# A change to a kernel

A Trainium2 kernel in raw Bass. Each change is traced through the code before it is run; then its result is given, and at the end why.

## The inputs

From the reference program:

~~~python
kernel_name = 'mk_flamingo_gated_d1_seqx_r8_84c938'
~~~

The reference program's inputs, by name, type and shape:

~~~text
x: float32 [32, 128, 128]
ctx_1024: float32 [32, 128, 128]
g_xattn: float32 [1]
g_ffn: float32 [1]
L0_xattn_W_qkv: float32 [128, 384]
L0_xattn_b_qkv: float32 [384]
L0_xattn_W_out: float32 [128, 128]
L0_xattn_b_out: float32 [128]
L0_ffn_Wg: float32 [128, 8]
L0_ffn_W1: float32 [8, 128, 512]
L0_ffn_b1: float32 [8, 512]
L0_ffn_W2: float32 [8, 512, 128]
L0_ffn_b2: float32 [8, 128]
~~~

## The kernel

This version passes the check below. Parts that the changes do not touch are left out, as marked.

~~~python
from contextlib import ExitStack
import concourse.bass as bass
from concourse import mybir
F32 = mybir.dt.float32
BF16 = mybir.dt.bfloat16
U32 = mybir.dt.uint32
ALU = mybir.AluOpType
ACT = mybir.ActivationFunctionType
AX = mybir.AxisListType
P = 128
GB = 4
BODY = 8
# ... lines 13 to 15 left out
REC = 2 * P + 2
def flamingo_kernel(nc, x, ctx_in, g_xattn, g_ffn, w_qkv, b_qkv, w_out, b_out, wg, w1, b1, w2, b2, consts, out):
    B, L, D = x.shape
    E, _, F = w1.shape
    T = B * L
    CAP = -(-T // E)
    HEADS = 16
    HD = D // HEADS
    HV = 32
    SCALE = float(HD) ** -0.5
    NG = B // GB
    GT = GB * L
    SLOTS = len(Q_PARTS)
    KR = SLOTS * HD
    KM = KR + 2
    FC = F // P
    ET = CAP // P
    NONE = 2 * T
# ... lines 34 to 36 left out
    with ExitStack() as ctx:
        def sb(name, shape, dt=F32):
            return ctx.enter_context(nc.sbuf_tensor(name, shape, dt))
        def ps(name):
            return ctx.enter_context(nc.psum_tensor(name, [P, 2, 512], F32))
        def sem(name):
            return ctx.enter_context(nc.semaphore(name))
        def sem2(name):
            return [sem(name + "0"), sem(name + "1")]
        rec_dram = nc.dram_tensor("rec_dram", (T, REC), F32).ap()
        S = ps("S")
        TS = ps("TS")
        O = ps("O")
        X = ps("X")
        cst = sb("cst", [P, 2 * P + GB * E + B])
        ident = cst[:, 0:P]
        iota = cst[:, 2 * P:2 * P + GB * E].rearrange("p (k e) -> p k e", e=E)
        token_code = cst[:, 2 * P + GB * E:]
# ... lines 55 to 63 left out
        wout = sb("wout", [P, D])
        wout_g = sb("wout_g", [P, D])
        bout = sb("bout", [P, D])
        bout_g = sb("bout_g", [P, D])
# ... lines 68 to 76 stand in the diff
        cT = [sb(f"cT{i}", [P, GT]) for i in range(2)]
        xn = sb("xn", [P, GB, D])
# ... lines 79 to 85 stand in the diff
        qp = [sb(f"qp{i}", [P, HEADS, GT], BF16) for i in range(2)]
        kp = [sb(f"kp{i}", [P, HEADS, GT], BF16) for i in range(2)]
        vals = [sb(f"vals{i}", [P, GB, HEADS, HV]) for i in range(2)]
        ones_row = sb("ones_row", [2 * HEADS, GT], BF16)
# ... lines 90 to 92 left out
        mrow = [sb(f"mrow{i}", [2 * HEADS, P], BF16) for i in range(2)]
        prob = [sb(f"prob{i}", [P, HEADS * L]) for i in range(2)]
        rl = sb("rl", [P, HEADS])
        on = [sb(f"on{i}", [P, D]) for i in range(2)]
# ... lines 97 to 103 stand in the diff
        lmax = sb("lmax", [P, GB])
        ldif = sb("ldif", [P, GB, E])
        lexp = sb("lexp", [P, GB, E])
        lsum = sb("lsum", [P, GB])
        cand = sb("cand", [P, GB, E])
        choice = sb("choice", [P, GB])
        mask = sb("mask", [P, GB, E], BF16)
        seen = sb("seen", [P, E], BF16)
        seen_g = sb("seen_g", [P, E])
        at_e = sb("at_e", [P, GB, E])
        loc = sb("loc", [P, GB])
        over = sb("over", [P, GB])
        base = sb("base", [P, GB])
# ... lines 117 to 125 stand in the diff
        yb = sb("yb", [P, CAP])
        gate2 = [sb(f"gate2_{i}", [P, ET]) for i in range(2)]
        tok = [sb(f"tok{i}", [P, ET], U32) for i in range(2)]
        fin = [sb(f"fin{i}", [P, ET, D]) for i in range(2)]
        s_cst, s_wqkv, s_bias, s_late = sem("s_cst"), sem("s_wqkv"), sem("s_bias"), sem("s_late")
        s_zero, s_vset, s_tanh, s_pset = sem("s_zero"), sem("s_vset"), sem("s_tanh"), sem("s_pset")
        x_in = [sem(f"x_in{i}") for i in range(3)]
        c_in, q_in, k_in, m_in = sem2("c_in"), sem2("q_in"), sem2("k_in"), sem2("m_in")
        x1_out, sent = sem("x1_out"), sem2("sent")
        p_cT, p_xT, p_q, p_k, p_v = sem("p_cT"), sem("p_xT"), sem("p_q"), sem("p_k"), sem("p_v")
        g_zero = sem("g_zero")
        v_ones, g_vals = sem("v_ones"), sem("g_vals")
        p_back, a_O, s_ones = sem("p_back"), sem("a_O"), sem("s_ones")
        p_S, p_m, p_T, p_O, p_oT, p_at = sem("p_S"), sem("p_m"), sem("p_T"), sem("p_O"), sem("p_oT"), sem("p_at")
# ... lines 140 to 154 stand in the diff
        x_v = x.rearrange("b p d -> p b d")
        out_v = out.rearrange("b p d -> p b d")
        out_rows = out.rearrange("b p d -> (b p) d")
        ctx_v = ctx_in.rearrange("b p d -> p b d")
        rec_v = rec_dram.rearrange("(e t p) c -> e p t c", t=ET, p=P)
        def per_batch(v, r, per=1):
            return v if r is None else r * (per * BODY) + v
        def per_group(v, r, per=1):
            return v if r is None else r * (per * BODY // GB) + v
        def is_batch(n):
            return 0 <= n < B
        def is_group(g):
            return 0 <= g < NG
        BATCH_TASKS = ("m", "at", "back", "oT")
        def x_tasks(c):
# ... lines 170 to 173 left out
            bank0 = [("m", c - 1), ("at", c - 5), second]
# ... lines 175 to 177 left out
        before = {}
# ... lines 179 to 191 left out
        def run_steps(step_fn, eng):
            for c in range(FIRST, LOOP0):
                step_fn(c, None)
            with eng.Fori(0, (LOOP1 - LOOP0) // BODY) as r:
# ... lines 196 to 201 left out
        def _(sp):
            sp.dma_start(x_sb[:, 0:GB, :], x_v[:, 0:GB, :]).then_inc(x_in[0], 16)
            sp.dma_start(cst[:], consts).then_inc(s_cst, 16)
            sp.dma_start(wqkv[:], w_qkv).then_inc(s_wqkv, 16)
            for i in range(2):
                sp.dma_start(bqk[:, i:i + 1], b_qkv[i * D:(i + 1) * D].rearrange("(h d o) -> d h o", d=HD, o=1),
                             allow_slow_non_contiguous=True).then_inc(s_bias, 16)
            sp.dma_start(gains[:, 0:1], g_xattn.rearrange("(a n) -> a n", a=1).broadcast_to([P, 1])).then_inc(s_bias, 16)
# ... lines 210 to 222 stand in the diff
                    if not isinstance(v, int):
                        sp.reg_mov(scratch, v)
            def late_loads():
                sp.dma_start(x_sb[:, GB:2 * GB, :], x_v[:, GB:2 * GB, :]).then_inc(x_in[1], 16)
                sp.dma_start(bv[:], b_qkv[2 * D:3 * D].rearrange("(a n) -> a n", a=1).broadcast_to([P, D])).then_inc(s_late, 16)
                sp.dma_start(bout[:], b_out.rearrange("(a n) -> a n", a=1).broadcast_to([P, D])).then_inc(s_late, 16)
                sp.dma_start(wout[:], w_out).then_inc(s_late, 16)
                sp.dma_start(wg_sb[:], wg).then_inc(s_late, 16)
            def step(c, r):
                j, g = c % GB, c // GB
                loads, stores = j == 1 and is_group(g + 2), j == 1 and is_group(g - 2)
                if j == 1:
                    ready(per_batch(c, r), per_group(g + 1, r), per_batch(GB * (g - 2) + GB, r))
                if is_batch(c - 1):
                    sp.wait_ge(a_m, per_batch(c, r))
                if loads and g + 2 >= 2:
                    sp.wait_ge(p_cT, per_group(g + 1, r))
                if stores:
                    sp.wait_ge(v_x1, per_batch(GB * (g - 2) + GB, r))
                if is_batch(c - 1):
                    n, p = c - 1, (c - 1) % 2
                    G = n // GB
                    t0 = (n % GB) * L
                    sp.dma_start(qp[G % 2][KR:KM, :, t0:t0 + L], mrow[p][:]).then_inc(m_in[p], 16)
                if loads:
                    sp.dma_start(c_sb[g % 2][:], ctx_v[:, bass.ds(per_group((g + 2) * GB, r, GB), GB), :]).then_inc(c_in[g % 2], 16)
                if stores:
                    sl = bass.ds(per_group((g - 2) * GB, r, GB), GB)
                    sp.dma_start(out_v[:, sl, :], x_sb[:, sl, :]).then_inc(x1_out, 16)
                if is_group(g + 1) and j in (2, 3):
                    H, p = g + 1, (g + 1) % 2
                    if j == 2:
                        ready(per_batch(4 * (GB * H - 5) + 4, r, 4), per_group(H + 1, r))
                        if H >= 2:
                            sp.wait_ge(p_T, per_batch(4 * (GB * H - 5) + 4, r, 4))
                        sp.wait_ge(g_k, per_group(H + 1, r))
                        sp.wait_ge(a_k, per_group(H + 1, r))
                    pieces = [("k", s) for s in range(SLOTS)] + [("q", s) for s in range(SLOTS)]
                    for side, s in (pieces[:8] if j == 2 else pieces[8:]):
                        if (side, s) == ("q", 0):
                            sp.wait_ge(g_q, per_group(H + 1, r))
                            sp.wait_ge(a_q, per_group(H + 1, r))
                        dst = (kp if side == "k" else qp)[p][s * HD:(s + 1) * HD, :, :]
                        src = parts[side == "k"][p][:, (K_PARTS if side == "k" else Q_PARTS)[s], :]
                        sp.dma_start(dst, src).then_inc((k_in if side == "k" else q_in)[p], 16)
                if c == -7:
                    late_loads()
                if c == 0:
                    sp.dma_start(x_sb[:, 2 * GB:, :], x_v[:, 2 * GB:, :]).then_inc(x_in[2], 16)
                if c == -1:
                    sp.wait_ge(v_ones, 1)
# ... lines 274 to 297 stand in the diff
        @block.tensor
        def _(pe):
            def group_task(name, idx, r):
                bank_free(pe, name, idx, r)
                if name == "cT":
                    pe.wait_ge(c_in[idx % 2], per_group(16 * (idx // 2) + 16, r, 8))
                    if idx == 0:
                        pe.wait_ge(s_cst, 16)
                    for k in range(GB):
# ... lines 307 to 313 stand in the diff
                elif name == "k":
                    pe.wait_ge(a_cT, per_group(idx + 1, r))
                    if idx == 0:
                        pe.wait_ge(s_vset, 1)
                    nc.tensor.matmul(X[:, 1, :], wk_dh[:], cT[idx % 2][:], start=True, stop=True).then_inc(p_k, 1)
                elif name == "q":
                    pe.wait_ge(a_xT, per_group(idx + 1, r))
                    nc.tensor.matmul(X[:, 0, :], wq_dh[:], xnT[:], start=True, stop=True).then_inc(p_q, 1)
                elif name == "v":
                    for k in range(GB):
                        mm = nc.tensor.matmul(X[:, 1, k * L:(k + 1) * L], cT[idx % 2][:, k * L:(k + 1) * L],
# ... lines 325 to 331 stand in the diff
                elif name == "lg":
                    pe.wait_ge(a_nT, per_group(idx + 1, r))
                    for k in range(GB):
                        mm = nc.tensor.matmul(X[:, 1, k * E:(k + 1) * E], xn2T[:, k * L:(k + 1) * L], wg_sb[:],
                                              start=True, stop=True)
                    mm.then_inc(p_lg, 1)
                elif name == "pos":
                    pe.wait_ge(v_mask, per_group(idx + 1, r))
                    for k in range(GB):
                        o = X[:, 1, k * E:(k + 1) * E]
# ... lines 342 to 344 left out
                        mm = nc.tensor.matmul(o, ones_b[:], seen[:], start=False, stop=True)
                    mm.then_inc(p_pos, 1)
            def scores(n, q, r):
# ... lines 348 to 351 left out
                if 4 * n + q >= 2:
                    pe.wait_ge(v_red, per_batch(4 * n + q - 1, r, 4))
                for h in range(4 * q, 4 * q + 4):
                    o = (h % 4) * L
                    mm = nc.tensor.matmul(S[:, q % 2, o:o + L], qp[G % 2][0:KR, h, t0:t0 + L],
                                          kp[G % 2][0:KR, h, t0:t0 + L], start=True, stop=True)
                mm.then_inc(p_S, 1)
            def shifted(n, q, r):
# ... lines 360 to 366 left out
                for h in range(4 * q, 4 * q + 4):
                    o = (h % 4) * L
                    mm = nc.tensor.matmul(TS[:, q % 2, o:o + L], kp[G % 2][0:KM, h, t0:t0 + L],
                                          qp[G % 2][0:KM, h, t0:t0 + L], start=True, stop=True)
                mm.then_inc(p_T, 1)
            def values(n, q, r):
                G, k = n // GB, n % GB
                pe.wait_ge(a_exp, per_batch(4 * n + q + 1, r, 4))
                if q == 0:
                    if k == 0:
                        pe.wait_ge(v_v, per_group(G + 1, r))
                    if n >= 2:
                        pe.wait_ge(a_O, per_batch(n - 1, r))
                for h in range(4 * q, 4 * q + 4):
                    i = h % 4
                    mm = nc.tensor.matmul(O[i * HV:(i + 1) * HV, n % 2, q * L:(q + 1) * L], vals[G % 2][:, k, h, :],
                                          prob[n % 2][:, h * L:(h + 1) * L], start=True, stop=True)
                if q == 3:
                    mm.then_inc(p_O, 1)
            def step(c, r):
# ... lines 387 to 390 left out
                for q in range(4):
# ... lines 392 to 395 left out
                    if q == 0 and is_batch(c - 1):
                        bank_free(pe, "m", c - 1, r)
                        pe.wait_ge(v_m, per_batch(c, r))
# ... lines 399 to 402 left out
                    if q == 1 and is_batch(c - 5):
                        bank_free(pe, "at", c - 5, r)
                        pe.wait_ge(a_oT, per_batch(c - 4, r))
                        nc.tensor.matmul(X[:, 0, 0:D], onT[(c - 5) % 2][:], wout_g[:], start=True, stop=True).then_inc(p_at, 1)
                    if q == 1 and is_batch(c - 4):
                        bank_free(pe, "back", c - 4, r)
                        pe.wait_ge(a_O, per_batch(c - 3, r))
                        for i in range(4):
                            mm = nc.tensor.transpose(X[:, 1, i * L:(i + 1) * L], oraw[c % 2][:, i * L:(i + 1) * L], ident)
                        mm.then_inc(p_back, 1)
                    if q == 3 and is_batch(c - 4):
                        bank_free(pe, "oT", c - 4, r)
                        pe.wait_ge(v_on, per_batch(c - 3, r))
                        nc.tensor.transpose(X[:, 1, 0:L], on[c % 2][:], ident).then_inc(p_oT, 1)
                    if is_batch(c - 3):
                        values(c - 3, q, r)
            run_steps(step, pe)
# ... lines 420 to 426 stand in the diff
                    mm = nc.tensor.transpose(S[:, e % 2, t * P:(t + 1) * P], xe[e % 2][:, t, 0:D], ident)
# ... lines 428 to 434 stand in the diff
                    bank = (TS if f % 2 == 0 else O)[:, f // 2, :]
                    nc.tensor.matmul(bank, w1s[e % 2][:, f * P:(f + 1) * P], xeT[e % 2][:], start=True, stop=True).then_inc(p_H, 1)
# ... lines 437 to 442 stand in the diff
                    for f in range(FC):
                        mm = nc.tensor.matmul(X[:, e % 2, t * P:(t + 1) * P], hid[e % 2][:, f, t * P:(t + 1) * P],
                                              w2s[e % 2][:, f, :], start=(f == 0), stop=(f == FC - 1))
                mm.then_inc(p_Y, 1)
# ... lines 447 to 454 left out
            with pe.Fori(0, (E - 4) // 2) as r:
# ... lines 456 to 459 left out
            turn(E - 1, None)
            hidden(E - 1, None)
# ... lines 462 to 464 left out
        def _(act):
            def proj(side, H, r):
                ready, done, bank = ((p_q, a_q, 0), (p_k, a_k, 1))[side]
                act.wait_ge(ready, per_group(H + 1, r))
# ... lines 469 to 472 left out
                bias = bq_s[:, 0:1] if side == 0 else bqk[:, 1:2]
                sc = SCALE if side == 0 else 1.0
                nc.scalar.activation(full[side][:], X[:, bank, :], ACT.Identity, bias=bias, scale=sc)
                nc.scalar.activation(parts[side][H % 2][:, 0, :], X[:, bank, :], ACT.Identity, bias=bias,
                                     scale=sc).then_inc(done, 1)
            def exps(n, q, r):
                act.wait_ge(p_T, per_batch(4 * n + q + 1, r, 4))
                if n >= 2:
                    if q == 0:
                        act.wait_ge(p_O, per_batch(n - 1, r))
# ... lines 483 to 488 stand in the diff
                    if n >= 2:
                        act.wait_ge(m_in[n % 2], per_batch(16 * (n // 2), r, 8))
                    nc.scalar.activation(mrow[n % 2][:], X[:, 0, 0:P // 2].bitcast(BF16)[0:2 * HEADS, :],
                                         ACT.Copy).then_inc(a_m, 1)
                if is_batch(c - 4):
# ... lines 494 to 497 left out
                    nc.scalar.activation(oraw[n % 2][:], O[:, n % 2, :], ACT.Copy).then_inc(a_O, 1)
                if is_batch(c - 2):
                    exps(c - 2, 0, r)
                if j == 2 and is_group(g + 2):
                    H = g + 2
# ... lines 503 to 505 left out
                    nc.scalar.activation(cT[H % 2][:], X[:, 1, :], ACT.Copy).then_inc(a_cT, 1)
                if j == 3 and is_group(g + 2):
                    proj(1, g + 2, r)
                if is_batch(c - 2):
# ... lines 510 to 515 stand in the diff
                    nc.scalar.activation(xn2T[:], X[:, 0, :], ACT.Copy).then_inc(a_nT, 1)
                if j == 2 and is_group(g + 2):
                    H = g + 2
                    act.wait_ge(p_xT, per_group(H + 1, r))
                    if H >= 1:
                        act.wait_ge(p_q, per_group(H, r))
                    nc.scalar.activation(xnT[:], X[:, 0, :], ACT.Copy).then_inc(a_xT, 1)
                if j == 3 and is_group(g + 2):
# ... lines 524 to 526 left out
                if is_batch(c - 4):
                    n = c - 4
                    act.wait_ge(p_oT, per_batch(n + 1, r))
                    if n >= 2:
                        act.wait_ge(p_at, per_batch(n - 1, r))
# ... lines 532 to 544 stand in the diff
            run_steps(step, act)
            def two(v, r, per=1):
                return v if r is None else r * (2 * per) + v
            def expert(e, r):
                p = e % 2
                act.wait_ge(p_eT, two(e + 1, r))
                if e >= 2:
                    act.wait_ge(p_H, two(4 * (e - 1), r, 4))
                nc.scalar.activation(xeT[p][:], S[:, p, :], ACT.Copy).then_inc(a_eT, 1)
                for f in (0, 2):
# ... lines 555 to 566 stand in the diff
            def fence(i):
                return V.tensor_tensor(fence_v[:, i:i + 1], ident[:, 0:1], ident[:, 0:1], ALU.mult)
            def top(n, q, r):
                dve.wait_ge(p_S, per_batch(4 * n + q + 1, r, 4))
                if n >= 2 and q == 0:
                    dve.wait_ge(v_m, per_batch(n - 1, r))
                V.tensor_reduce(negm[n % 2][:, 4 * q:4 * q + 4], S[:, q % 2, :].rearrange("p (h k) -> p h k", h=4),
                                AX.X, ALU.max, negate=True).then_inc(v_red, 1)
            def split_max(n, r):
                dve.wait_ge(v_red, per_batch(4 * n + 4, r, 4))
                if n >= 2:
                    dve.wait_ge(p_m, per_batch(n - 1, r))
                V.tensor_copy(mpart[n % 2][:, 0, :], negm[n % 2][:]).then_inc(v_m1, 1)
                dve.wait_ge(v_m1, per_batch(n + 1, r))
                V.tensor_tensor(mpart[n % 2][:, 1, :], negm[n % 2][:], mpart[n % 2][:, 0, :], ALU.subtract).then_inc(v_m, 1)
            def normalise(n, r):
                o = X[:, 1, :].rearrange("p (h v) -> p h v", v=HV)
                dve.wait_ge(p_back, per_batch(n + 1, r))
                if n >= 1:
                    dve.wait_ge(v_on, per_batch(n, r))
                V.reciprocal(rl[:], o[:, :, HD]).then_inc(v_rl, 1)
                dve.wait_ge(v_rl, per_batch(n + 1, r))
                if n >= 2:
                    dve.wait_ge(p_oT, per_batch(n - 1, r))
                V.tensor_tensor(on[n % 2][:].rearrange("p (h d) -> p h d", d=HD), o[:, :, 0:HD],
                                rl[:].unsqueeze(2).broadcast_to([P, HEADS, HD]), ALU.mult).then_inc(v_on, 1)
            def residual(n, r):
                dve.wait_ge(p_at, per_batch(n + 1, r))
                dve.wait_ge(g_xb, per_group(n // GB + 1, r))
                row = x_sb[:, bass.ds(per_batch(n, r), 1), :].rearrange("p o d -> p (o d)")
                V.tensor_tensor(row, X[:, 0, 0:D], row, ALU.add).then_inc(v_x1, 1)
                dve.wait_ge(v_x1, per_batch(n + 1, r))
                fence(0)
                V.bn_stats(st2[:, n % GB, :], row).then_inc(v_st2, 1)
            def moments2(G, r):
                dve.wait_ge(v_st2, per_batch(GB * G + GB, r))
                fence(1)
# ... lines 604 to 620 stand in the diff
                    dve.wait_ge(x_in[H], 16)
                fence(2)
                for k in range(GB):
                    row = x_sb[:, bass.ds(per_group(H * GB + k, r, GB), 1), :].rearrange("p o d -> p (o d)")
                    mm = V.bn_stats(st1[:, k, :], row)
                mm.then_inc(v_st1, 1)
                dve.wait_ge(v_st1, per_group(H + 1, r))
                fence(2)
# ... lines 629 to 642 stand in the diff
                    dve.wait_ge(g_vals, 2)
                if G >= 2:
                    dve.wait_ge(p_O, per_batch(GB * (G - 2) + GB, r))
                V.tensor_tensor(vals[G % 2][:, :, :, 0:HD], X[:, 1, :].rearrange("p (k h d) -> p k h d", k=GB, d=HD),
                                bv[:].rearrange("p (h d) -> p h d", d=HD).unsqueeze(1).broadcast_to([P, GB, HEADS, HD]),
                                ALU.add).then_inc(v_v, 1)
            ROUTE = 6
            def route(G, r):
                def link(ins, i):
                    ins.then_inc(v_route, 1)
# ... lines 653 to 655 left out
                V.tensor_tensor(ldif[:], lgs[:], lmax[:].unsqueeze(2).broadcast_to([P, GB, E]), ALU.subtract).then_inc(v_ldif, 1)
                link(V.tensor_tensor(cand[:], lgs[:], lmax[:].unsqueeze(2).broadcast_to([P, GB, E]), ALU.is_lt), 2)
                link(V.scalar_tensor_tensor(cand[:], cand[:], float(E), iota, ALU.mult, ALU.add), 3)
                link(V.tensor_reduce(choice[:], cand[:], AX.X, ALU.min), 4)
                link(V.tensor_reduce(seen_g[:], mask[:].rearrange("p k e -> p e k"), AX.X, ALU.add), 5)
                link(V.tensor_tensor(seen[:], seen[:], seen_g[:], ALU.add), 6)
                V.tensor_tensor(mask[:], iota, choice[:].unsqueeze(2).broadcast_to([P, GB, E]), ALU.is_equal).then_inc(v_mask, 1)
# ... lines 663 to 669 stand in the diff
                V.tensor_tensor(at_e[:].rearrange("p k e -> p (k e)"), X[:, 1, 0:GB * E],
                                mask[:].rearrange("p k e -> p (k e)"), ALU.mult).then_inc(v_pos, 1)
            def place(G, r):
                def link(ins, i):
                    ins.then_inc(v_place, 1)
# ... lines 675 to 677 left out
                V.tensor_reduce(lsum[:], lexp[:], AX.X, ALU.add)
                link(V.tensor_reduce(loc[:], at_e[:], AX.X, ALU.add), 1)
                V.tensor_scalar(over[:], loc[:], float(CAP), float(NONE), ALU.is_ge, ALU.mult)
                link(V.scalar_tensor_tensor(base[:], choice[:], float(CAP), loc[:], ALU.mult, ALU.add), 2)
                link(V.tensor_tensor(slot[G % 2][:], base[:], over[:], ALU.add), 3)
                link(V.reciprocal(rec[G % 2][:, :, 2 * D], lsum[:]), 4)
                link(V.tensor_copy(rec[G % 2][:, :, 2 * D + 1], token_code[:, bass.ds(per_group(G * GB, r, GB), GB)]), 5)
# ... lines 685 to 694 stand in the diff
                    value_rows(g, r)
                if is_batch(c):
                    top(c, 1, r)
# ... lines 698 to 703 left out
                if j == 1 and is_group(g + 2):
                    moments1(g + 2, r)
                if j == 2 and is_group(g - 2):
                    logits(g - 2, r)
                if j == 3 and is_group(g - 2):
# ... lines 709 to 712 left out
                if j == 0 and is_group(g - 2):
# ... lines 714 to 731 left out
            for c in range(FIRST, LOOP0):
                if c == -4:
                    dve.wait_ge(s_late, 64)
                    dve.wait_ge(s_tanh, 1)
                    V.tensor_scalar(wout_g[:], wout[:], tg[:, 0:1], None, ALU.mult)
                    V.tensor_scalar(bout_g[:], bout[:], tg[:, 0:1], None, ALU.mult).then_inc(s_vset, 1)
                step(c, None)
            with dve.Fori(0, (LOOP1 - LOOP0) // BODY) as r:
# ... lines 740 to 743 left out
            def two(v, r, per=1):
                return v if r is None else r * (2 * per) + v
            def relus(e, r):
                p = e % 2
                for f in (1, 3):
# ... lines 749 to 772 stand in the diff
            relus(2, None)
            finish(1, None)
            with dve.Fori(0, (E - 4) // 2) as r:
# ... lines 776 to 778 left out
            relus(E - 1, None)
            finish(E - 2, None)
            finish(E - 1, None)
        @block.gpsimd
        def _(pool):
# ... lines 784 to 794 stand in the diff
                if H >= 1:
                    pool.wait_ge((g_q, g_k)[side], per_group(H, r))
                first = parts[side][p][:, 0, :]
                G_.tensor_tensor(rest[side][:], full[side][:], first, ALU.subtract)
                G_.tensor_tensor(parts[side][p][:, 1, :], full[side][:], first, ALU.subtract).then_inc(g_spl, 1)
                pool.wait_ge(g_spl, per_group(turn + 1, r, 2))
                G_.tensor_tensor(parts[side][p][:, 2, :], rest[side][:], parts[side][p][:, 1, :],
                                 ALU.subtract).then_inc((g_q, g_k)[side], 1)
            def scatter(G, r):
# ... lines 804 to 812 stand in the diff
                                          bounds_check=T - 1, oob_is_err=False).then_inc(sent[p], 16)
# ... lines 814 to 848 stand in the diff
                pool.wait_ge(v_fin, e + 1 if r is None else r * 2 + (e + 1))
                pool.wait_ge(v_tok, e + 1 if r is None else r * 2 + (e + 1))
                pool.wait_ge(g_fence, r * 2 + (NG + e))
                fence()
                for t in range(ET):
                    G_.indirect_dma_start(out_rows, bass.IndirectOffsetOnAxis(tok[p][:, t:t + 1], 0), fin[p][:, t, :], None,
                                          bounds_check=T - 1, oob_is_err=False).then_inc(fin_out[p], 16)
            pool.wait_ge(x1_out, 16 * NG)
            with pool.Fori(0, E // 2) as r:
# ... lines 858 to 883 left out
~~~

## The check

Each version is built for the chip and then run in the instruction-level simulator with its race detector on. The run must end, and the outputs must be finite and agree with the reference within bounds. A version can fail by a data race, a semaphore race, a deadlock, NaN or inf, wrong values, a read of memory that it has not written, or a refusal by the build. The simulator fills memory that was never written with NaN and refuses most reads of bytes that still belong to an earlier tile.

## Change 1, to the kernel above

~~~diff
--- before.py
+++ after.py
@@ -68,9 +68,10 @@
         wg_sb = sb("wg_sb", [P, E])
         gains = sb("gains", [P, 2])
         tg = sb("tg", [P, 2])
-        pool_c = sb("pool_c", [P, 2, GB])
-        zeros = sb("zeros", [P, T // P // 8 * REC])
+        pool_c = sb("pool_c", [P, 3, GB])
+        zeros = sb("zeros", [P, REC])
         fence_v = sb("fence_v", [P, 4])
+        fence_a = sb("fence_a", [P, 2])
         fence_p = sb("fence_p", [P, 1])
         x_sb = sb("x_sb", [P, B, D])
         c_sb = [sb(f"c_sb{i}", [P, GB, D]) for i in range(2)]
@@ -79,7 +80,7 @@
         xnT = sb("xnT", [P, GT])
         st1 = sb("st1", [P, GB, 6])
         mv1 = sb("mv1", [P, GB, 2])
-        rs1 = sb("rs1", [P, 2, GB])
+        rs1 = sb("rs1", [P, 4, GB])
         full = [sb(f"full_{s}", [P, GT]) for s in "qk"]
         rest = [sb(f"rest_{s}", [P, GT]) for s in "qk"]
         parts = [[sb(f"parts_{s}{i}", [P, 3, GT], BF16) for i in range(2)] for s in "qk"]
@@ -97,7 +98,7 @@
         onT = [sb(f"onT{i}", [P, L]) for i in range(2)]
         st2 = sb("st2", [P, GB, 6])
         mv2 = sb("mv2", [P, GB, 2])
-        rs2 = sb("rs2", [P, 2, GB])
+        rs2 = sb("rs2", [P, 4, GB])
         rec = [sb(f"rec{i}", [P, GB, REC]) for i in range(2)]
         xn2T = sb("xn2T", [P, GT])
         lgs = sb("lgs", [P, GB, E])
@@ -117,9 +118,12 @@
         slot = [sb(f"slot{i}", [P, GB], U32) for i in range(2)]
         w1s = [sb(f"w1s{i}", [P, F]) for i in range(2)]
         w2s = [sb(f"w2s{i}", [P, FC, D]) for i in range(2)]
-        b1s = [sb(f"b1s{i}", [P, FC]) for i in range(2)]
-        b2s = [sb(f"b2s{i}", [P, D]) for i in range(2)]
-        xe = [sb(f"xe{i}", [P, ET, REC]) for i in range(2)]
+        b1_all = sb("b1_all", [P, E, FC])
+        b2_all = sb("b2_all", [P, E, D])
+        b1_act = [sb(f"b1_act{i}", [P, 1, FC]) for i in range(2)]
+        b1_dve = [sb(f"b1_dve{i}", [P, 1, FC]) for i in range(2)]
+        xe = [sb(f"xe{i}", [P, ET, D]) for i in range(2)]
+        xr = [sb(f"xr{i}", [P, ET, REC - D]) for i in range(2)]
         xeT = [sb(f"xeT{i}", [P, CAP]) for i in range(2)]
         hid = [qp[i][:, 0:8, :].rearrange("p h n -> p (h n)").bitcast(F32).rearrange("p (f n) -> p f n", f=FC)
                for i in range(2)]
@@ -140,15 +144,16 @@
         p_nT, p_lg, p_pos = sem("p_nT"), sem("p_lg"), sem("p_pos")
         a_cT, a_xT, a_q, a_k, a_m = sem("a_cT"), sem("a_xT"), sem("a_q"), sem("a_k"), sem("a_m")
         a_exp, a_oT, a_nT, a_lexp, a_rec = sem("a_exp"), sem("a_oT"), sem("a_nT"), sem("a_lexp"), sem("a_rec")
-        v_st1, v_mv1, v_xn, v_v, v_red, v_m1, v_m = (sem("v_st1"), sem("v_mv1"), sem("v_xn"), sem("v_v"), sem("v_red"),
+        v_st1, v_mv1, a_xn, v_v, v_red, v_m1, v_m = (sem("v_st1"), sem("v_mv1"), sem("a_xn"), sem("v_v"), sem("v_red"),
                                                      sem("v_m1"), sem("v_m"))
-        v_rl, v_on, v_x1, v_st2, v_mv2, v_xn2 = sem("v_rl"), sem("v_on"), sem("v_x1"), sem("v_st2"), sem("v_mv2"), sem("v_xn2")
+        v_rl, v_on, v_x1, v_st2, v_mv2, a_xn2 = sem("v_rl"), sem("v_on"), sem("v_x1"), sem("v_st2"), sem("v_mv2"), sem("a_xn2")
         v_lg, v_ldif, v_route, v_mask, v_pos, v_place, v_slot = (sem("v_lg"), sem("v_ldif"), sem("v_route"), sem("v_mask"),
                                                                 sem("v_pos"), sem("v_place"), sem("v_slot"))
         g_e1, g_rs1, g_e2, g_rs2, g_xb, g_spl, g_q, g_k = (sem("g_e1"), sem("g_rs1"), sem("g_e2"), sem("g_rs2"), sem("g_xb"),
                                                            sem("g_spl"), sem("g_q"), sem("g_k"))
         g_fence = sem("g_fence")
-        w_in, e_in, fin_out = sem2("w_in"), sem2("e_in"), sem2("fin_out")
+        w1_in, w2_in, xe_in, xr_in, fin_out = sem2("w1_in"), sem2("w2_in"), sem2("xe_in"), sem2("xr_in"), sem2("fin_out")
+        b12_in = sem("b12_in")
         p_eT, p_H, p_Y = sem("p_eT"), sem("p_H"), sem("p_Y")
         a_eT, a_H, v_H, v_yb, v_gate2, v_tok, v_fin = (sem("a_eT"), sem("a_H"), sem("v_H"), sem("v_yb"), sem("v_gate2"),
                                                        sem("v_tok"), sem("v_fin"))
@@ -210,13 +215,10 @@
             sp.dma_start(gains[:, 1:2], g_ffn.rearrange("(a n) -> a n", a=1).broadcast_to([P, 1])).then_inc(s_bias, 16)
             def moved(view, offset):
                 return view if offset is None else bass.AP(view.tensor, offset, view.ap)
-            def weights(p, e, at):
-                a1, a2, a3, a4 = at
-                sp.dma_start(w1s[p][:], moved(w1[e], a1)).then_inc(w_in[p], 16)
-                sp.dma_start(w2s[p][:], moved(w2[e].rearrange("(f p) n -> p f n", p=P), a2)).then_inc(w_in[p], 16)
-                sp.dma_start(b1s[p][:], moved(b1[e].rearrange("(f p) -> p f", p=P), a3),
-                             allow_slow_non_contiguous=True).then_inc(w_in[p], 16)
-                sp.dma_start(b2s[p][:], moved(b2[e:e + 1].broadcast_to([P, D]), a4)).then_inc(w_in[p], 16)
+            def load_w1(e, at):
+                sp.dma_start(w1s[e % 2][:], moved(w1[e % 2], at)).then_inc(w1_in[e % 2], 16)
+            def load_w2(e, at):
+                sp.dma_start(w2s[e % 2][:], moved(w2[e % 2].rearrange("(f p) n -> p f n", p=P), at)).then_inc(w2_in[e % 2], 16)
             scratch = sp.alloc_register("ready")
             def ready(*values):
                 for v in values:
@@ -274,24 +276,37 @@
                     for i in range(2):
                         sp.dma_start(kp[i][KR:KM, :, :], ones_row[:]).then_inc(s_ones, 16)
                 if c == 2:
-                    weights(0, 0, (None,) * 4)
-                    weights(1, 1, (None,) * 4)
+                    for e in range(2):
+                        load_w1(e, None)
+                        load_w2(e, None)
+                    sp.dma_start(b1_all[:], b1.rearrange("e (f p) -> p e f", p=P),
+                                 allow_slow_non_contiguous=True).then_inc(b12_in, 16)
+                    sp.dma_start(b2_all[:], b2.rearrange("(a e) n -> a (e n)", a=1).broadcast_to([P, E * D])).then_inc(b12_in, 16)
             run_steps(step, sp)
-            def records(e, at):
-                sp.dma_start(xe[e % 2][:], moved(rec_v[e], at)).then_inc(e_in[e % 2], 16)
+            def load_xe(e, at):
+                sp.dma_start(xe[e % 2][:], moved(rec_v[e % 2][:, :, 0:D], at)).then_inc(xe_in[e % 2], 16)
+            def load_xr(e, at):
+                sp.dma_start(xr[e % 2][:], moved(rec_v[e % 2][:, :, D:REC], at)).then_inc(xr_in[e % 2], 16)
             for p in range(2):
-                sp.wait_ge(sent[p], 64 + 16 * GB * (NG // 2))
-            records(0, None)
-            records(1, None)
+                sp.wait_ge(sent[p], 16 + 16 * GB * (NG // 2))
+            for e in range(2):
+                load_xe(e, None)
+            for e in range(2):
+                load_xr(e, None)
             with sp.Fori(0, (E - 2) // 2) as r:
                 for e in (2, 3):
-                    w_at, rec_at = r * (2 * D * F) + e * D * F, r * (2 * CAP * REC) + e * CAP * REC
-                    at = (w_at, w_at, r * (2 * F) + e * F, r * (2 * D) + e * D)
-                    through = r * 2 + (e - 1)
-                    ready(w_at * 4, at[2] * 4, at[3] * 4, rec_at * 4)
+                    w_at, xe_at = r * (2 * D * F) + e * D * F, r * (2 * CAP * REC) + e * CAP * REC
+                    xr_at = r * (2 * CAP * REC) + (e * CAP * REC + D)
+                    turned, used, through = r * 2 + (e - 1), r * 8 + 4 * (e - 1), r * 2 + (e - 1)
+                    ready(w_at * 4, xe_at * 4, xr_at * 4, turned, used, through)
+                    sp.wait_ge(p_eT, turned)
+                    load_xe(e, xe_at)
+                    sp.wait_ge(p_H, used)
+                    load_w1(e, w_at)
+                    sp.wait_ge(p_Y, through)
+                    load_w2(e, w_at)
                     sp.wait_ge(v_fin, through)
-                    records(e, rec_at)
-                    weights(e % 2, 0, at)
+                    load_xr(e, xr_at)
             sp.wait_ge(x1_out, 16 * NG)
             for p in range(2):
                 sp.wait_ge(fin_out[p], 16 * ET * (E // 2))
@@ -307,7 +322,7 @@
                         mm = nc.tensor.transpose(X[:, 1, k * L:(k + 1) * L], c_sb[idx % 2][:, k, :], ident)
                     mm.then_inc(p_cT, 1)
                 elif name == "xT":
-                    pe.wait_ge(v_xn, per_group(idx + 1, r))
+                    pe.wait_ge(a_xn, per_group(idx + 1, r))
                     for k in range(GB):
                         mm = nc.tensor.transpose(X[:, 0, k * L:(k + 1) * L], xn[:, k, :], ident)
                     mm.then_inc(p_xT, 1)
@@ -325,7 +340,7 @@
                                               wqkv[:, 2 * D:3 * D], start=True, stop=True)
                     mm.then_inc(p_v, 1)
                 elif name == "nT":
-                    pe.wait_ge(v_xn2, per_group(idx + 1, r))
+                    pe.wait_ge(a_xn2, per_group(idx + 1, r))
                     for k in range(GB):
                         mm = nc.tensor.transpose(X[:, 0, k * L:(k + 1) * L], rec[idx % 2][:, k, 0:D], ident)
                     mm.then_inc(p_nT, 1)
@@ -420,7 +435,7 @@
             def two(v, r, per=1):
                 return v if r is None else r * (2 * per) + v
             def turn(e, r):
-                pe.wait_ge(e_in[e % 2], two(16 * (e // 2) + 16, r, 8))
+                pe.wait_ge(xe_in[e % 2], two(16 * (e // 2) + 16, r, 8))
                 if e >= 2:
                     pe.wait_ge(a_eT, two(e - 1, r))
                 for t in range(ET):
@@ -428,7 +443,7 @@
                 mm.then_inc(p_eT, 1)
             def hidden(e, r):
                 pe.wait_ge(a_eT, two(e + 1, r))
-                pe.wait_ge(w_in[e % 2], two(64 * (e // 2) + 64, r, 32))
+                pe.wait_ge(w1_in[e % 2], two(16 * (e // 2) + 16, r, 8))
                 for f in range(FC):
                     if e >= 1:
                         pe.wait_ge(a_H if f % 2 == 0 else v_H, two(2 * (e - 1) + f // 2 + 1, r, 2))
@@ -437,6 +452,7 @@
             def outputs(e, r):
                 pe.wait_ge(a_H, two(2 * e + 2, r, 2))
                 pe.wait_ge(v_H, two(2 * e + 2, r, 2))
+                pe.wait_ge(w2_in[e % 2], two(16 * (e // 2) + 16, r, 8))
                 if e >= 2:
                     pe.wait_ge(v_yb, two(e - 1, r))
                 for t in range(ET):
@@ -483,6 +499,11 @@
                 nc.scalar.activation(prob[n % 2][:, q * 512:(q + 1) * 512], TS[:, q % 2, :], ACT.Exp).then_inc(a_exp, 1)
             def step(c, r):
                 j, g = c % GB, c // GB
+                if j == 1 and is_group(g - 2):
+                    G = g - 2
+                    act.wait_ge(g_rs2, per_group(G + 1, r))
+                    act.wait_ge(sent[G % 2], per_group(64 * (G // 2) + 16, r, 32))
+                    norm(lambda k: rec[G % 2][:, k, 0:D], G, r, rs2).then_inc(a_xn2, 1)
                 if is_batch(c - 1):
                     n = c - 1
                     act.wait_ge(p_m, per_batch(n + 1, r))
@@ -510,6 +531,12 @@
                     exps(c - 2, 1, r)
                 if is_batch(c - 2):
                     exps(c - 2, 2, r)
+                if j == 1 and is_group(g + 2):
+                    H = g + 2
+                    act.wait_ge(g_rs1, per_group(H + 1, r))
+                    if H >= 1:
+                        act.wait_ge(p_xT, per_group(H, r))
+                    norm(lambda k: xn[:, k, :], H, r, rs1).then_inc(a_xn, 1)
                 if j == 1 and is_group(g - 2):
                     G = g - 2
                     act.wait_ge(p_nT, per_group(G + 1, r))
@@ -532,13 +559,18 @@
                     nc.scalar.activation(onT[n % 2][:], X[:, 1, 0:L], ACT.Copy).then_inc(a_oT, 1)
                 if j == 1 and is_group(g - 2):
                     G = g - 2
-                    act.wait_ge(v_xn2, per_group(G + 1, r))
                     nc.scalar.activation(rec[G % 2][:, :, D:2 * D], x_sb[:, bass.ds(per_group(G * GB, r, GB), GB), :],
                                          ACT.Copy).then_inc(a_rec, 1)
                 if j == 2 and is_group(g - 2):
                     G = g - 2
                     act.wait_ge(v_ldif, per_group(G + 1, r))
                     nc.scalar.activation(lexp[:], ldif[:], ACT.Exp).then_inc(a_lexp, 1)
+            def norm(dst, H, r, rs):
+                nc.scalar.activation(fence_a[:, 0 if rs is rs1 else 1:1 if rs is rs1 else 2], ident[:, 0:1], ACT.Copy)
+                for k in range(GB):
+                    row = x_sb[:, bass.ds(per_group(H * GB + k, r, GB), 1), :].rearrange("p o d -> p (o d)")
+                    ins = nc.scalar.activation(dst(k), row, ACT.Identity, bias=rs[:, 3, k:k + 1], scale=rs[:, 1, k:k + 1])
+                return ins
             act.wait_ge(s_bias, 64)
             nc.scalar.activation(tg[:], gains[:], ACT.Tanh).then_inc(s_tanh, 1)
             act.wait_ge(s_vset, 1)
@@ -555,12 +587,20 @@
                     act.wait_ge(p_H, two(4 * e + f + 1, r, 4))
                     if e >= 2 and f == 0:
                         act.wait_ge(p_Y, two(e - 1, r))
-                    nc.scalar.activation(hid[p][:, f, :], TS[:, f // 2, :], ACT.Relu, bias=b1s[p][:, f:f + 1]).then_inc(a_H, 1)
+                    nc.scalar.activation(hid[p][:, f, :], TS[:, f // 2, :], ACT.Relu, bias=b1_act[p][:, 0, f:f + 1]).then_inc(a_H, 1)
+                if e < E - 1:
+                    load_b1(e + 1, r)
+            def load_b1(e, r):
+                nc.scalar.activation(b1_act[e % 2][:], b1_all[:, bass.ds(two(e, r), 1), :], ACT.Copy)
+            act.wait_ge(b12_in, 32)
+            load_b1(0, None)
             expert(0, None)
             expert(1, None)
-            with act.Fori(0, (E - 2) // 2) as r:
+            with act.Fori(0, (E - 4) // 2) as r:
                 for e in (2, 3):
                     expert(e, r)
+            for e in (E - 2, E - 1):
+                expert(e, None)
         @block.vector
         def _(dve):
             V = nc.vector
@@ -604,17 +644,9 @@
                 for k in range(GB):
                     mm = V.bn_aggr(mv2[:, k, :], st2[:, k, :])
                 mm.then_inc(v_mv2, 1)
-            def normed2(G, r):
-                dve.wait_ge(g_rs2, per_group(G + 1, r))
-                dve.wait_ge(sent[G % 2], per_group(64 * (G // 2) + 64, r, 32))
-                for k in range(GB):
-                    row = x_sb[:, bass.ds(per_group(G * GB + k, r, GB), 1), :].rearrange("p o d -> p (o d)")
-                    mm = V.tensor_scalar(rec[G % 2][:, k, 0:D], row, mv2[:, k, 0:1], rs2[:, 1, k:k + 1],
-                                         ALU.subtract, ALU.mult)
-                mm.then_inc(v_xn2, 1)
             def moments1(H, r):
                 if H >= 1:
-                    dve.wait_ge(v_xn, per_group(H, r))
+                    dve.wait_ge(a_xn, per_group(H, r))
                 else:
                     dve.wait_ge(x_in[0], 16)
                 if H in (1, 2):
@@ -629,14 +661,6 @@
                 for k in range(GB):
                     mm = V.bn_aggr(mv1[:, k, :], st1[:, k, :])
                 mm.then_inc(v_mv1, 1)
-            def normed1(H, r):
-                dve.wait_ge(g_rs1, per_group(H + 1, r))
-                if H >= 1:
-                    dve.wait_ge(p_xT, per_group(H, r))
-                for k in range(GB):
-                    row = x_sb[:, bass.ds(per_group(H * GB + k, r, GB), 1), :].rearrange("p o d -> p (o d)")
-                    mm = V.tensor_scalar(xn[:, k, :], row, mv1[:, k, 0:1], rs1[:, 1, k:k + 1], ALU.subtract, ALU.mult)
-                mm.then_inc(v_xn, 1)
             def value_rows(G, r):
                 dve.wait_ge(p_v, per_group(G + 1, r))
                 if G == 0:
@@ -663,7 +687,8 @@
             PLACE = 5
             def logits(G, r):
                 dve.wait_ge(p_lg, per_group(G + 1, r))
-                dve.wait_ge(v_xn2, per_group(G + 1, r))
+                if G >= 1:
+                    dve.wait_ge(v_slot, per_group(G, r))
                 V.tensor_copy(lgs[:].rearrange("p k e -> p (k e)"), X[:, 1, 0:GB * E]).then_inc(v_lg, 1)
             def positions(G, r):
                 dve.wait_ge(p_pos, per_group(G + 1, r))
@@ -685,10 +710,6 @@
                 fence(3).then_inc(v_slot, 1)
             def step(c, r):
                 j, g = c % GB, c // GB
-                if j == 1 and is_group(g - 2):
-                    normed2(g - 2, r)
-                if j == 2 and is_group(g + 2):
-                    normed1(g + 2, r)
                 if is_batch(c):
                     top(c, 0, r)
                 if j == 0 and is_group(g):
@@ -749,24 +770,30 @@
                     dve.wait_ge(p_H, two(4 * e + f + 1, r, 4))
                     if e >= 2 and f == 1:
                         dve.wait_ge(p_Y, two(e - 1, r))
-                    V.tensor_scalar(hid[p][:, f, :], O[:, f // 2, :], b1s[p][:, f:f + 1], 0.0, ALU.add, ALU.max).then_inc(v_H, 1)
+                    if f == 1 and e < E - 1:
+                        load_b1(e + 1, r)
+                    V.tensor_scalar(hid[p][:, f, :], O[:, f // 2, :], b1_dve[p][:, 0, f:f + 1], 0.0, ALU.add, ALU.max).then_inc(v_H, 1)
+            def load_b1(e, r):
+                V.tensor_copy(b1_dve[e % 2][:], b1_all[:, bass.ds(two(e, r), 1), :])
             def finish(e, r):
                 p = e % 2
-                dve.wait_ge(e_in[p], two(16 * (e // 2) + 16, r, 8))
+                dve.wait_ge(xr_in[p], two(16 * (e // 2) + 16, r, 8))
                 if e >= 2:
                     dve.wait_ge(fin_out[p], two(64 * (e // 2), r, 32))
-                V.tensor_scalar(gate2[p][:], xe[p][:, :, 2 * D], tg[:, 1:2], None, ALU.mult).then_inc(v_gate2, 1)
-                V.tensor_scalar(tok[p][:], xe[p][:, :, 2 * D + 1], -1.0, float(NONE), ALU.mult, ALU.add).then_inc(v_tok, 1)
+                V.tensor_scalar(gate2[p][:], xr[p][:, :, D], tg[:, 1:2], None, ALU.mult).then_inc(v_gate2, 1)
+                V.tensor_scalar(tok[p][:], xr[p][:, :, D + 1], -1.0, float(NONE), ALU.mult, ALU.add).then_inc(v_tok, 1)
                 dve.wait_ge(p_Y, two(e + 1, r))
                 if e >= 1:
                     dve.wait_ge(v_fin, two(e, r))
                 V.tensor_tensor(yb[:].rearrange("p (t n) -> p t n", n=D), X[:, p, :].rearrange("p (t n) -> p t n", n=D),
-                                b2s[p][:].unsqueeze(1).broadcast_to([P, ET, D]), ALU.add).then_inc(v_yb, 1)
+                                b2_all[:, bass.ds(two(e, r), 1), :].broadcast_to([P, ET, D]), ALU.add).then_inc(v_yb, 1)
                 dve.wait_ge(v_yb, two(e + 1, r))
                 for t in range(ET):
                     mm = V.scalar_tensor_tensor(fin[p][:, t, :], yb[:, t * D:(t + 1) * D], gate2[p][:, t:t + 1],
-                                                xe[p][:, t, D:2 * D], ALU.mult, ALU.add)
+                                                xr[p][:, t, 0:D], ALU.mult, ALU.add)
                 mm.then_inc(v_fin, 1)
+            dve.wait_ge(b12_in, 32)
+            load_b1(0, None)
             relus(0, None)
             relus(1, None)
             finish(0, None)
@@ -784,11 +811,16 @@
             G_ = nc.gpsimd
             def fence():
                 return G_.tensor_tensor(fence_p[:], pool_c[:, 0, 0:1], pool_c[:, 0, 0:1], ALU.add).then_inc(g_fence, 1)
-            def root(H, r, mv, rs, ready, e, done):
+            def root(H, r, mv, rs, ready, e, done, used):
                 pool.wait_ge(ready, per_group(H + 1, r))
-                G_.tensor_tensor(rs[:, 0, :], mv[:, :, 1], pool_c[:, 0, :], ALU.add).then_inc(e, 1)
-                pool.wait_ge(e, per_group(H + 1, r))
-                G_.tensor_tensor(rs[:, 1, :], rs[:, 0, :], pool_c[:, 1, :], ALU.pow).then_inc(done, 1)
+                if H >= 1:
+                    pool.wait_ge(used, per_group(H, r))
+                G_.tensor_tensor(rs[:, 0, :], mv[:, :, 1], pool_c[:, 0, :], ALU.add)
+                G_.tensor_tensor(rs[:, 2, :], pool_c[:, 2, :], mv[:, :, 0], ALU.subtract).then_inc(e, 1)
+                pool.wait_ge(e, per_group(2 * H + 1, r, 2))
+                G_.tensor_tensor(rs[:, 1, :], rs[:, 0, :], pool_c[:, 1, :], ALU.pow).then_inc(e, 1)
+                pool.wait_ge(e, per_group(2 * H + 2, r, 2))
+                G_.tensor_tensor(rs[:, 3, :], rs[:, 2, :], rs[:, 1, :], ALU.mult).then_inc(done, 1)
             def split(side, H, r):
                 p, turn = H % 2, 2 * H + (0 if side == 1 else 1)
                 pool.wait_ge((a_q, a_k)[side], per_group(H + 1, r))
@@ -804,9 +836,11 @@
                 p = G % 2
                 if G == 0:
                     for q in sent:
-                        pool.wait_ge(q, 64)
+                        pool.wait_ge(q, 16)
                 pool.wait_ge(v_slot, per_group(G + 1, r))
                 pool.wait_ge(a_rec, per_group(G + 1, r))
+                if G == NG - 1:
+                    pool.wait_ge(g_fence, NG - 1)
                 fence()
                 for k in range(GB):
                     G_.indirect_dma_start(rec_dram, bass.IndirectOffsetOnAxis(slot[p][:, k:k + 1], 0), rec[p][:, k, :], None,
@@ -814,35 +848,39 @@
             def step(c, r):
                 j, g = c % GB, c // GB
                 if j == 0 and is_group(g - 2):
-                    root(g - 2, r, mv2, rs2, v_mv2, g_e2, g_rs2)
+                    root(g - 2, r, mv2, rs2, v_mv2, g_e2, g_rs2, a_xn2)
+                if j == 0 and g - 3 == NG - 2:
+                    scatter(NG - 2, None)
+                if c == 0:
+                    pool.wait_ge(s_zero, 1)
+                    for i in range(2):
+                        pool.dma_start(rec_dram[i * (T // 2):(i + 1) * (T // 2), :].rearrange("(p a) c -> p a c", p=P),
+                                       zeros[:].unsqueeze(1).broadcast_to([P, T // P // 2, REC])).then_inc(sent[i], 16)
                 if j == 0 and is_group(g + 1):
                     split(1, g + 1, r)
                 if j == 1 and is_group(g + 2):
-                    root(g + 2, r, mv1, rs1, v_mv1, g_e1, g_rs1)
+                    root(g + 2, r, mv1, rs1, v_mv1, g_e1, g_rs1, a_xn)
                 if j == 1 and is_group(g + 1):
                     split(0, g + 1, r)
                 if j == 2 and is_group(g + 1):
                     H = g + 1
-                    pool.wait_ge(v_xn, per_group(H + 1, r))
+                    pool.wait_ge(a_xn, per_group(H + 1, r))
                     if H <= 0:
                         pool.wait_ge(s_vset, 2)
                     rows = x_sb[:, bass.ds(per_group(H * GB, r, GB), GB), :]
                     G_.tensor_tensor(rows, rows, bout_g[:].unsqueeze(1).broadcast_to([P, GB, D]), ALU.add).then_inc(g_xb, 1)
-                if j == 3 and is_group(g - 2):
+                if j == 3 and is_group(g - 2) and g - 2 != NG - 2:
                     scatter(g - 2, r)
             G_.memset(pool_c[:, 0, :], EPS)
-            G_.memset(pool_c[:, 1, :], -0.5).then_inc(s_pset, 1)
+            G_.memset(pool_c[:, 1, :], -0.5)
+            G_.memset(pool_c[:, 2, :], 0.0).then_inc(s_pset, 1)
+            G_.memset(zeros[:], 0.0).then_inc(s_zero, 1)
             for i in range(2):
                 G_.memset(vals[i][:, :, :, HD:HV], 0.0).then_inc(g_zero, 1)
             pool.wait_ge(g_zero, 2)
             for i in range(2):
                 G_.memset(vals[i][:, :, :, HD:HD + 1], 1.0).then_inc(g_vals, 1)
-            G_.memset(zeros[:], 0.0).then_inc(s_zero, 1)
             pool.wait_ge(s_pset, 1)
-            pool.wait_ge(s_zero, 1)
-            for i in range(8):
-                pool.dma_start(rec_dram[i * (T // 8):(i + 1) * (T // 8), :].rearrange("(p a) c -> p (a c)", p=P),
-                               zeros[:]).then_inc(sent[i % 2], 16)
             run_steps(step, pool)
             def rows_out(e, r):
                 p = e % 2
~~~

### Trace

1. The diff, hunk by hunk.
   - Buffers: `pool_c` has 3 rows, `rs1`/`rs2` have 4, `zeros` shrinks to `[P, REC]`, and `fence_a` is new. `b1_all`, `b2_all`, `b1_act`, `b1_dve` replace `b1s`, `b2s`. `xe` splits into `xe` and `xr`.
   - Semaphores: `a_xn`, `a_xn2` replace `v_xn`, `v_xn2`. `w1_in`, `w2_in`, `xe_in`, `xr_in`, `b12_in` replace `w_in`, `e_in`.
   - SP: separate weight and record loads, whole-tensor bias loads, `sent` base 16 instead of 64.
   - PE: waits renamed, and `outputs` gains a `w2_in` wait.
   - ACT: takes over both normalisations through `norm`, plus `load_b1`; its loop is shortened by one turn.
   - DVE: `normed1`/`normed2` removed, `logits` waits on `v_slot`, `load_b1` added, `finish` reads `xr` and `b2_all`.
   - Pool: `root` grows, zeroing becomes two DMAs at `c == 0`, and `scatter(NG - 2)` moves.

2. Space. With CAP = 512, `xe` plus `xr` keep the old `xe` total. `b2_all` adds E*D*4 bytes, while `zeros` and the old biases shrink. The hidden buffers are not all printed, so no total can be formed.

3. Does the `norm` arithmetic match? `root` writes row 0 = var + EPS, row 2 = 0 - mean, row 1 = row 0 ** -0.5, row 3 = -mean * rstd. ACT computes scale * x + bias with rows 1 and 3, which is (x - mean) * rstd. The Trainium skill's ScalarE page allows `[128,1]` pointers for both scale and bias, so the operands are legal.

4. `e` in `root`: two increments per group. H = 0 waits 1 and 2; H = 1 waits 3 and 4. In the loop, `per_group(2 * H + 1, r, 2)` adds 4 per body of two groups. The counts agree. `pool.wait_ge(used, per_group(H, r))` protects rows 1 and 3 from being overwritten while ACT reads them.

5. What did the removed DVE blocks order?
   - `mv1`/`st1`: `moments1` now waits `a_xn` >= H, which follows Pool's read of `mv1`.
   - `mv2`: `moments2(G+1)` names no Pool wait, but `logits(G)` waits `p_lg`, which follows `a_nT`, `p_nT`, `a_xn2` and hence Pool's root. `logits(G)` sits at j == 2 of g = G+2, before the next group's residuals finish.
   - `rec` columns 2D and 2D+1: DVE no longer waits `sent` itself, but the same `p_lg` chain includes ACT's `sent` wait.
   - The lost `v_xn2` wait before `a_rec`: `norm` runs earlier in the same ACT step and carries the `sent` wait.

6. Can the normalisations deadlock? At j == 1, ACT's first wait needs `root(g-2)` from j == 0, fed by DVE's moments. `norm(g+2)` needs `moments1` of the same step, after score reductions that PE supplies. ACT's `xn2T` copy is consumed at j == 2. The exact PE slot is left out; no printed wait closes a cycle.

7. `sent`: one zero DMA per parity gives 16, then 64 per scatter. G = 2 waits 80, and SP's end wait is 16 + 64*(NG/2). Scatter 0 waits both zero DMAs. Source and destination are both `[P, T/P/2, REC]`, and `s_zero` guards the memset. `scatter(NG-2)` now sits next to `scatter(NG-1)`; `pool.wait_ge(g_fence, NG - 1)` orders the two writes of `fence_p`, since NG-1 fences precede it.

8. Expert loads, r = 0, e = 2: `turned` 1, `used` 4, `through` 1. These are expert 0's transpose, four hidden matmuls, outputs and finish, so each buffer is free when reloaded. For e = 3 they are 2, 8, 2. Offsets are e*D*F and e*CAP*REC, with +D for `xr`. `xr` column D is old 2D. All agree. `b2_all` is 3-D against a flat source, but the unchanged `kp[i][KR:KM, :, :]` load from `ones_row` also has differing shapes.

9. ACT `load_b1`: is the bias written before it is read? After `load_b1(e)`, `expert(e)` issues the `xeT` copy with `a_eT`. PE's `hidden(e)` waits `a_eT` and ACT then waits `p_H`. An ACT instruction after the load has therefore completed, also at e = 0. Overwriting the other slot comes after `p_H` for f = 2, which PE issues only after `a_H` of the previous expert's second relu. `expert(0, None)` and `expert(1, None)`, turns 2..E-3 in the loop and the two tail experts cover all E.

10. DVE `load_b1`, e >= 1. The copy for e+1 precedes the f == 1 relu, whose `v_H` PE needs before `hidden(e+1)` f == 1, and DVE waits for that `p_H`. That closes the read-after-write for experts 1 and later.

11. DVE `load_b1`, e = 0. The sequence is `dve.wait_ge(b12_in, 32)`, `load_b1(0, None)`, then in `relus(0)` `p_H` >= 2, `load_b1(1)`, and the `tensor_scalar` reading `b1_dve[0][:, 0, 1:2]`. Does anything prove the first copy complete? It increments nothing. PE's `hidden(0)` waits only `a_eT` and `w1_in`, because the `v_H` wait is under `if e >= 1`. So `p_H` >= 2 can be met with no DVE event behind it.

12. Is queue order enough there? The Trainium skill's VectorE page says the drain between ops does not make a same-engine read-after-write safe. It also reports that one intervening op removed the stale read in its measurement, and `load_b1(1)` is such an op. So the silicon value may be right. As an ordering between accesses, though, there is no semaphore. The kernel orders same-engine reuse elsewhere by waits: `dve.wait_ge(v_rl, ...)` before `rl` is read, `v_yb` before `yb`.

13. A second gap is next to it. `relus(1)` calls `load_b1(2)`, overwriting `b1_dve[0]`, after `p_H` >= 6. PE's f == 1 matmul there waits `v_H` >= 1 only, so the f == 3 relu of expert 0, which reads `b1_dve[0]`, has no completion behind it. From e = 2 on, the `v_yb` wait of `finish(e-2)` lies between and closes it.

14. Weighing. Counts, offsets, operands and hand-offs between engines hold. What remains is the unsignalled bias copy on DVE at expert 0, followed by the overwrite at expert 1. Both are met on every schedule by a check that demands a semaphore between accesses. Values would probably still be right, so a detector that accepts the intervening op would let the first gap pass. The forecast is a data race on `b1_dve[0]`, with passing as the alternative.

Verdict before the run: it fails with a data race (chance of passing: 42 in 100).

### Result

The version failed with a data race.

~~~text
RaceCondition: Single-core race (core 0)
READ(b1_dve0) without proper synchronization with prior op WRITE(b1_dve0) which is DVE instruction #636, but this READ is only synchronized with DVE instructions through #635.
Prior Instruction I-5205 : DVE TensorCopy wait:S[b12_in]>=32 out=[dt.float32@b1_dve0_set:[[4, 128], [1, 4]]] in=[dt.float32@b1_all_set:[[32, 128], [1, 4]]] 
Current Instruction I-5208 : DVE TensorScalarPtr out=[dt.float32@qp0_set+512:[[4096, 128], [1, 512]]] in=[dt.float32@O_set:[[1024, 128], [1, 512]], dt.float32@b1_dve0_set+1:[[4, 128], [1, 1]], 0] op0=AluOpType.add reverse0=False op1=AluOpType.max reverse1=False apply_transpose=False is_tensor_scalar_addr=False is_scalar_tensor_tensor=False is_tensor_tensor_scan=False negate_second_output=False  update:S[v_H]++1
~~~

## Trying a fix

Step 11 found it: I-5205 is `load_b1(0, None)`, DVE instruction #636, and I-5208 is the f == 1 relu reading `b1_dve[0]`, synchronized only through #635. The copy needs its own increment and wait. Step 13's overwrite is mended by waiting on `v_H`.

~~~diff
--- before.py
+++ after.py
@@ -155,4 +155,5 @@
         w1_in, w2_in, xe_in, xr_in, fin_out = sem2("w1_in"), sem2("w2_in"), sem2("xe_in"), sem2("xr_in"), sem2("fin_out")
         b12_in = sem("b12_in")
+        v_b1 = sem("v_b1")
         p_eT, p_H, p_Y = sem("p_eT"), sem("p_H"), sem("p_Y")
         a_eT, a_H, v_H, v_yb, v_gate2, v_tok, v_fin = (sem("a_eT"), sem("a_H"), sem("v_H"), sem("v_yb"), sem("v_gate2"),
@@ -772,8 +773,10 @@
                         dve.wait_ge(p_Y, two(e - 1, r))
                     if f == 1 and e < E - 1:
+                        if e >= 1:
+                            dve.wait_ge(v_H, two(2 * e, r, 2))
                         load_b1(e + 1, r)
                     V.tensor_scalar(hid[p][:, f, :], O[:, f // 2, :], b1_dve[p][:, 0, f:f + 1], 0.0, ALU.add, ALU.max).then_inc(v_H, 1)
             def load_b1(e, r):
-                V.tensor_copy(b1_dve[e % 2][:], b1_all[:, bass.ds(two(e, r), 1), :])
+                return V.tensor_copy(b1_dve[e % 2][:], b1_all[:, bass.ds(two(e, r), 1), :])
             def finish(e, r):
                 p = e % 2
@@ -794,5 +797,6 @@
                 mm.then_inc(v_fin, 1)
             dve.wait_ge(b12_in, 32)
-            load_b1(0, None)
+            load_b1(0, None).then_inc(v_b1, 1)
+            dve.wait_ge(v_b1, 1)
             relus(0, None)
             relus(1, None)
~~~

The wait on `v_b1` proves the first copy complete before any relu. Before expert e's prefetch, `v_H` >= 2e proves both relus of expert e-1 done, and a loop turn adds 4, matching its two experts. Both waits name earlier DVE work, so neither can deadlock. One more semaphore is taken and no buffer space. A fault hidden in the left-out turns or the expert phase's tail is the main remaining risk. Chance of passing: 80 in 100.

The patched version passed the check.

The run confirms that the patched version has no race left that the check reports; it was not run on a chip. The patch cures the fault by a completion wait: DVE waits out its first copy before `relus(0)`. No run tested the `v_H` wait alone, and whether it is needed rests on left-out PE lines that order `hidden(1)` and `outputs(0)`. ACT's `load_b1` needs no mending, as step 9 shows.

## Why change 1 failed

The deciding rule comes from the message: an earlier write on DVE must be covered by a synchronisation before DVE reads it, and queue order does not count. Before the change PE waited on `w_in`, which counted the DMA into `b1s`, before it raised `p_H`. On a chip the Trainium skill's VectorE page, as step 12 reports it, makes a stale read unlikely, so probably only the checker objects.

The trace in hindsight. Step 11 decided it and holds, but its words "no DVE event behind it" are too wide: `p_H` follows `a_eT`, `xe_in`, `sent` and so DVE's `v_slot`; no DVE event at or after the copy is behind it. Step 13's counts hold too: PE's f == 1 matmul of `hidden(1)` waits `v_H` >= 1, and expert 0's f == 3 relu is `v_H` 2. The patched version waits `v_H` >= 2 before that overwrite; no run reported the gap alone. The result settles step 12's doubt about the detector: an intervening op does not satisfy it. Steps 2, 6 and 13 rested partly on left-out lines, step 13 on PE issuing `hidden(1)` before `outputs(0)`, as did step 5's account of when the next group's residuals and `place` run.

To carry over. When a DMA-loaded operand is replaced by a copy made on the consuming engine, trace the first trip separately: check that an increment of that copy, or of a later compute instruction on its engine, is waited on before the first read, and that an increment of the last reader, or of a later compute instruction on its engine, is waited on, directly or through a chain of waits, before the slot is overwritten; where both accesses are on one engine, an explicit drain between them serves too.
